# A change to a kernel

A Trainium2 kernel in raw Bass. Each change is traced through the code before it is run; then its result is given, and at the end why.

## The inputs

From the reference program:

~~~python
kernel_name = 'mk_conv_seq_d2_conv_nchw512_8b27bb'
~~~

The reference program's inputs, by name, type and shape:

~~~text
x: float32 [1, 512, 64, 64]
L0_conv_gn_w: float32 [512]
L0_conv_gn_b: float32 [512]
L0_conv_wq: float32 [512, 512]
L0_conv_bq: float32 [512]
L0_conv_wk: float32 [512, 512]
L0_conv_bk: float32 [512]
L0_conv_wv: float32 [512, 512]
L0_conv_bv: float32 [512]
L0_conv_wo: float32 [512, 512]
L0_conv_bo: float32 [512]
L1_conv_w_qkv: float32 [1536, 512]
L1_conv_w_dw: float32 [1536, 1, 5, 5]
L1_conv_w_pw: float32 [192, 8, 8]
L1_conv_w_proj: float32 [512, 1024]
L1_conv_bn_gamma: float32 [512]
L1_conv_bn_beta: float32 [512]
~~~

## The kernel

This version passes the check below. Parts that the changes do not touch are left out, as marked.

~~~python
from contextlib import ExitStack
import concourse.bass as bass
from concourse import mybir
F32 = mybir.dt.float32
F32R = mybir.dt.float32r
ALU = mybir.AluOpType
ACT = mybir.ActivationFunctionType
AX = mybir.AxisListType
P = 128
C = 512
IMG = 64
N = IMG * IMG
KC = C // P
BANK = 512
CHUNKS = N // BANK
GN_GROUP = 16
GN_EPS = 1e-6
HEADS = 16
HD = C // HEADS
SCALE = float(HD) ** -0.5
CREDIT = 8
def done(n):
    return n + CREDIT
class Scratch:
    def __init__(self, nc):
        self.qh = nc.dram_tensor("scratch_qh", (C, N), F32, kind="Internal").ap()
        self.ql = nc.dram_tensor("scratch_ql", (C, N), F32, kind="Internal").ap()
        self.kh = nc.dram_tensor("scratch_kh", (C, N), F32, kind="Internal").ap()
        self.kl = nc.dram_tensor("scratch_kl", (C, N), F32, kind="Internal").ap()
        self.num = nc.dram_tensor("scratch_num", (2, GROUPS, P, N), F32, kind="Internal").ap()
# ... lines 31 to 52 stand in the diff
        dev = sb("a_dev", [P, KC])
        spread = sb("a_spread", [P, KC])
        mean = sb("a_mean", [P, KC])
        rstd = sb("a_rstd", [P, KC])
# ... lines 57 to 61 left out
        bias = sb("a_bias", [P, 2, KC])
        ps = [ctx.enter_context(nc.psum_tensor(f"a_ps{i}", [P, BANK], F32)) for i in range(8)]
        x_in = [sem(f"a_x_in{n}") for n in range(CHUNKS)]
        par_in = sem("a_par_in")
        w_in = {r: sem(f"a_w_in_{r}") for r in "qkv"}
# ... lines 67 to 78 left out
        x_high = sem("a_x_high")
        x_low = sem("a_x_low")
        mm_done = sem("a_mm_done")
        high_done = sem("a_high_done")
        low_done = sem("a_low_done")
        v_done = sem("a_v_done")
        stored = [sem(f"a_stored_{r}") for r in "qk"]
        block = ctx.enter_context(nc.Block())
# ... lines 87 to 89 left out
        def _(sp):
            for n in range(CHUNKS):
                sp.dma_start(xs(n), x.rearrange("(k p) n -> p k n", p=P)[
                    :, :, n * BANK:(n + 1) * BANK]).then_inc(x_in[n], 16)
            sp.dma_start(par[:], chan).then_inc(par_in, 16)
            sp.dma_start(gmean[:], group_mean).then_inc(par_in, 16)
            sp.dma_start(bv_rows[:], bv.partition_broadcast(P)).then_inc(par_in, 16)
            for r, src in (("q", wqT), ("k", wkT), ("v", wvT)):
                sp.dma_start(w[r][:], src.rearrange("(k p) o -> p k o", p=P)).then_inc(w_in[r], 16)
            for n in range(CHUNKS):
                for r, (hi_d, lo_d) in enumerate(((scr.qh, scr.ql), (scr.kh, scr.kl))):
                    sp.wait_ge(low_done, n * 8 + 4 * r + 4)
                    for dst, src in ((hi_d, high), (lo_d, low)):
                        sp.dma_start(dst.rearrange("(k p) n -> p k n", p=P)[:, :, n * BANK:(n + 1) * BANK],
                                     src[:, r, :, :].bitcast(F32)).then_inc(stored[r], 16)
            for s in stored:
                sp.wait_ge(s, CHUNKS * 2 * 16)
        @block.vector
        def _(dve):
            links = 0
            def link(ins):
                nonlocal links
                links += 1
                ins.then_inc(stat, 1)
                dve.wait_ge(stat, links)
# ... lines 115 to 121 stand in the diff
                dve.wait_ge(x_in[n], 16)
                for k in range(KC):
                    last = dve.bn_stats(stats[:, k, n, :], v_tok[:, n * KC + k, :])
                if n == 2:
                    low_x(0)
# ... lines 127 to 131 left out
            def affine(norm):
                dve.sem_inc(moments, 1)
# ... lines 134 to 137 left out
                dve.tensor_tensor(spread[:], dev[:], mv[:, :, 1], ALU.add).then_inc(spread_ready, 1)
                dve.wait_ge(gsum, 2 * norm + 2)
                dve.tensor_scalar(var[:], ps[1][:, 0:KC], GN_EPS, None, ALU.add).then_inc(var_ready, 1)
# ... lines 141 to 166 left out
            dve.sem_inc(coef, 1)
            low_w("q", 0)
            for r in range(2):
                dve.wait_ge(shift_mm, r + 1)
                dve.tensor_tensor(bias[:, r, :], ps[6 + r][:, 0:KC], par[:, :, 2 + r], ALU.add).then_inc(bias_ready, 1)
# ... lines 172 to 176 left out
            for n in range(CHUNKS):
                if n + 1 < CHUNKS:
                    low_x(n + 1)
                for m in range(8):
                    r, t = m // 4, m % 4
# ... lines 182 to 196 stand in the diff
        def _(act):
# ... lines 198 to 204 stand in the diff
                for k in range(KC):
                    act.activation(w_hi[r][:, k, :], w[r][:, k, :], ACT.Identity,
                                   scale=aff[:, norm, 0, k:k + 1]).then_inc(w_high, 1)
            high_x(0)
# ... lines 209 to 215 left out
            high_w("k", 1)
            high_w("v", 1)
            for n in range(CHUNKS):
                if 2 <= n + 1 < CHUNKS:
# ... lines 220 to 232 stand in the diff
            pe.wait_ge(par_in, 16 * 3)
            for norm in range(2):
                pe.wait_ge(moments, norm + 1)
                pe.matmul(ps[0][:, 0:KC], gmean[:], mv[:, :, 0], start=True, stop=True).then_inc(gsum, 1)
                pe.wait_ge(spread_ready, norm + 1)
                pe.matmul(ps[1][:, 0:KC], gmean[:], spread[:], start=True, stop=True).then_inc(gsum, 1)
            pe.wait_ge(coef, 2)
            for r, name in enumerate("qk"):
                pe.wait_ge(w_in[name], 16)
                for t in range(KC):
                    for k in range(KC):
                        mm = pe.matmul(ps[6 + r][:, t:t + 1], w[name][:, k, t * P:(t + 1) * P], aff[:, r, 1, k:k + 1],
                                       start=(k == 0), stop=(k == KC - 1))
# ... lines 246 to 259 stand in the diff
                        pe.wait_ge(wide_ready, 1)
                        pe.wait_ge(low_done, 5)
                        for k in range(KC):
                            mm = pe.matmul(ps[4][:], wide[:, k, :], w["v"][:, k, :], start=(k == 0), stop=(k == KC - 1))
                        mm.then_inc(shift_mm, 1)
                    if n == 1 and m == 0:
                        pe.wait_ge(bias_ready, 3)
                    if m == 0:
                        pe.wait_ge(x_high, n + 1)
# ... lines 269 to 278 left out
                    if m == 0:
                        pe.wait_ge(x_low, n + 1)
                    for k in range(KC):
                        pe.matmul(ps[g % 8][:], *operands(hi, x_lo, k), start=False, stop=False)
                    if n == 0:
                        pe.wait_ge(w_low, (r + 1) * KC)
# ... lines 285 to 291 stand in the diff
    PAIRS = KT // 2
    HS = 2 * KT
    OCT = 8
    OCTS = KT // OCT
    ADDS = 5
    RAW = 7
    SUMS = 3 * HD
    FULL = SUMS + 2
    QT = UNIT // P
    MAXES = QT * CHUNKS
    RING = 4
    MAX_CREDIT = 16 * MAXES
    HEADS_PER_TURN = 4
# ... lines 305 to 307 left out
    PBUF = 2 * OCT
    QBUF = 4
    EARLY = 2
    PER_PAIR = MAXES // PAIRS
    AHEAD = MAXES + EARLY * PER_PAIR
    T_AT = PER_PAIR
    RUN = 2
    OUT_AT = 2 * RUN
    with ExitStack() as ctx:
        def sb(name, shape, dt=F32):
            return ctx.enter_context(nc.sbuf_tensor(name, shape, dt))
        def pb(name, shape):
            return ctx.enter_context(nc.psum_tensor(name, shape, F32))
        def sem(name):
# ... lines 322 to 342 stand in the diff
        shift_in = sem("b_shift_in")
        scored = sem("b_scored")
        exped = sem("b_exped")
        times_v_done = sem("b_times_v_done")
        pool_added = sem("b_pool_added")
        den_done = sem("b_den_done")
        max_mm = sem("b_max_mm")
        max_read = sem("b_max_read")
        top_ready = sem("b_top_ready")
        turned = sem("b_turned")
        shift_high = sem("b_shift_high")
        shift_low = sem("b_shift_low")
        out_read = sem("b_out_read")
        den_read = sem("b_den_read")
        out_stored = sem("b_out_stored")
        den_stored = sem("b_den_stored")
        counted = (*k_in, *q_in, v_in, shift_in, scored, exped, times_v_done, pool_added,
                   den_done, max_mm, max_read, top_ready, turned, shift_high, shift_low, out_read, den_read, out_stored,
# ... lines 361 to 367 stand in the diff
        for pair in range(PAIRS):
            USES += [("max", PER_PAIR * pair + n, pair) for n in range(PER_PAIR - 1)]
            if pair % (OCT // 2) == OCT // 2 - 1:
                USES.append(("den", pair // (OCT // 2), pair))
            USES.append(("max", PER_PAIR * pair + PER_PAIR - 1, pair))
# ... lines 373 to 376 left out
        START = [("max", m) for m in range(MAXES + T_AT)] + [("turn", 0)]
        START += [("max", m) for m in range(MAXES + T_AT, AHEAD)]
        def bank_of(c, kind, n):
            return (c + PLACE[kind, n]) % RING
        def start_bank(j):
            return (j - len(START)) % RING
        def await_read(eng, u, kind, n):
            if kind == "max":
                eng.wait_ge(max_read, maxima(AHEAD + u * MAXES + n + 1))
# ... lines 386 to 389 left out
        def await_start(eng, j):
            kind, n = START[j]
            if kind == "max":
                eng.wait_ge(max_read, maxima(n + 1))
            else:
                eng.wait_ge(shift_low, done(1))
        def bank_free(eng, u, kind, n):
            j = PLACE[kind, n] - RING
            while True:
                if j < 0:
                    if is_unit(u, 0):
                        return await_start(eng, j + len(START))
                    u, j = u - 1, j + len(USES)
                kind, n, pair = USES[j]
# ... lines 404 to 410 left out
        def maxima(n):
            return n + MAX_CREDIT
        def is_unit(u, n):
            return isinstance(u, int) and u == n
        def back(bank, n, period):
            return next(d for d in range(1, period) if bank((n - d) % period) == bank(n))
        def units(i):
            for place in range(TURN):
# ... lines 419 to 442 stand in the diff
                    at = c * UNIT + half * BANK
                    sp.dma_start(scr.att[:, head, :, at:at + BANK],
                                 outn[half * 2 * HD:(half + 1) * 2 * HD, :]).then_inc(out_stored, 16)
            def store_den(u, head, c, o):
                sp.wait_ge(den_read, done(u * OCTS + o + 1))
                for half in (1, 0):
                    at = c * UNIT + half * BANK
                    sp.dma_start(scr.att_den[head, o, :, at:at + BANK],
                                 outd[half * 2 * HD:(half + 1) * 2 * HD:HD, :]).then_inc(den_stored, 16)
            def load_x(part):
# ... lines 453 to 464 stand in the diff
                        old = (u - 1, head if c else head - 1, (c - 1) % UNITS)
                        store_den(*old, OCTS - 2)
# ... lines 467 to 475 stand in the diff
                        store_den(*old, OCTS - 1)
# ... lines 477 to 483 stand in the diff
            turn(TURNS - 1, False, True)
            store_den(ALL - 1, HEADS - 1, UNITS - 1, OCTS - 2)
            store(ALL - 1, HEADS - 1, UNITS - 1)
            store_den(ALL - 1, HEADS - 1, UNITS - 1, OCTS - 1)
# ... lines 488 to 490 left out
        def _(pool):
            def eight_steps(g, b):
                p = prob[:, b * OCT:(b + 1) * OCT, :]
                pool.wait_ge(den_done, done(g - 1))
                for s, tiles, before in ((0, (0, 1, 2, 3), 0), (1, (4, 5, 6), 3)):
                    acc = sums[:, b, s, :]
                    pool.wait_ge(exped, done((g * OCT + tiles[1] + 1) * 2))
                    pool.tensor_tensor(acc, p[:, tiles[0], :], p[:, tiles[1], :], ALU.add).then_inc(pool_added, 1)
                    for n, tile in enumerate(tiles[2:]):
                        pool.wait_ge(pool_added, done(g * ADDS + before + n + 1))
                        pool.wait_ge(exped, done((g * OCT + tile + 1) * 2))
                        pool.tensor_tensor(acc, acc, p[:, tile, :], ALU.add).then_inc(pool_added, 1)
            with pool.Fori(0, ALL * OCTS // 2) as j:
                for b in range(2):
                    eight_steps(j * 2 + b, b)
        def max_part(pair):
            n = (pair + EARLY) % PAIRS * PER_PAIR
# ... lines 508 to 522 stand in the diff
                pe.matmul(pscore[score_bank(hs)][:], kst[0:FULL, par, kt * P:(kt + 1) * P],
                          qst[0:FULL, b, at], start=True, stop=True).then_inc(scored, 1)
            def times_v(u, head, par, c, pair):
                if pair == 0:
                    pe.wait_ge(out_read, done(u))
                    if c == 0:
                        pe.wait_ge(v_in, done(head + 1))
                pe.wait_ge(exped, done(u * HS + (2 * pair + 2) * 2))
                for half in range(2):
                    for odd in range(2):
                        kt = 2 * pair + odd
                        row = (half * 2 + odd) * HD
                        mm = pe.matmul(pout[row:row + HD, :], vst[:, par, kt, :],
                                       prob[:, kt % PBUF, half * BANK:(half + 1) * BANK],
                                       start=(pair == 0), stop=(pair == PAIRS - 1))
                mm.then_inc(times_v_done, 1)
            def denominators(bank, u, o):
                pe.wait_ge(pool_added, done((u * OCTS + o + 1) * ADDS))
                pe.wait_ge(exped, done((u * OCTS + o + 1) * OCT * 2))
                for half in range(2):
                    for s in range(2):
                        row = (half * 2 + s) * HD
                        pe.matmul(pmax[bank][row:row + 1, :], ones[:],
                                  sums[:, o % 2, s, half * BANK:(half + 1) * BANK], start=True, stop=False)
                for half in range(2):
                    for s in range(2):
                        row, at = (half * 2 + s) * HD, s * (BANK // 2)
                        mm = pe.matmul(pmax[bank][row:row + 1, at:at + BANK // 2], ones[:],
# ... lines 551 to 567 stand in the diff
                    pe.wait_ge(shift_in, done((u + 1) * 32))
                    for pair in range(PAIRS):
                        ahead, products = max_part(pair)
                        target = place + ahead
                        if final and target >= TURN:
                            products = ()
                        t_par, t_buf = target // UNITS % 2, target % QBUF
                        if pair == PAIRS - EARLY and products:
                            pe.wait_ge(q_in[t_buf], done((i * (TURN // QBUF) + target // QBUF + 1) * 48))
                            if target % UNITS == 0:
                                pe.wait_ge(k_in[t_par], done((i * (HEADS_PER_TURN // 2) + target // UNITS // 2 + 1) * 48))
# ... lines 579 to 585 stand in the diff
                                one_maximum(part)
                        if pair % RUN == RUN - 1:
                            for old in range(pair - 2 * RUN + 1, pair - RUN + 1):
# ... lines 589 to 592 left out
                        if pair % (OCT // 2) == OCT // 2 - 1:
                            o = pair // (OCT // 2)
                            if o or behind:
                                bank_free(pe, u, "den", o)
                                denominators(bank_of(c, "den", o), u if o else u - 1, (o - 1) % OCTS)
# ... lines 598 to 604 stand in the diff
            turn(TURNS - 1, False, True)
            for pair in range(PAIRS - RUN, PAIRS):
                times_v(ALL - 1, HEADS - 1, 1, UNITS - 1, pair)
# ... lines 608 to 610 left out
        def _(act):
            def read_out(u):
                act.wait_ge(times_v_done, done((u + 1) * PAIRS))
                act.wait_ge(out_stored, done(u * 32))
                act.activation(outn[:], pout[:], ACT.Copy).then_inc(out_read, 1)
            def read_den(bank, u, o):
# ... lines 617 to 626 stand in the diff
            def unit(u, head, par, c, behind, values, shift):
                for kt in range(KT):
                    if kt % 2 == 0:
                        act.wait_ge(times_v_done, done(u * PAIRS + kt // 2 - PBUF // 2 + 1))
# ... lines 631 to 638 left out
                    if values and kt == OCT + OCT // 2:
                        act.wait_ge(times_v_done, done(head * UNITS * PAIRS))
                        copy_v(head + 1, 1 - par)
                    for half in range(2):
                        hs = 2 * kt + half
                        act.wait_ge(scored, done(u * HS + hs + 1))
                        act.activation(prob[:, kt % PBUF, half * BANK:(half + 1) * BANK],
# ... lines 646 to 658 stand in the diff
            turn(TURNS - 1, False, True)
            read_den(bank_of(UNITS - 1, "den", OCTS - 1), ALL - 1, OCTS - 2)
            read_out(ALL - 1)
# ... lines 662 to 690 stand in the diff
                        ahead, products = max_part(pair)
                        if final and place + ahead >= TURN:
# ... lines 693 to 704 stand in the diff
def stage_output(nc, x1, x_in, chan_o, woT, ident_d, scr):
    R2 = 0.5 ** 0.5
    RING = 3
    WIDE = N // 2
    with ExitStack() as ctx:
        def sb(name, shape, dt=F32):
            return ctx.enter_context(nc.sbuf_tensor(name, shape, dt))
        def pb(name):
            return ctx.enter_context(nc.psum_tensor(name, [P, BANK], F32))
        def sem(name):
            return ctx.enter_context(nc.semaphore(name))
        w = sb("c_w", [P, KC, C])
        w_hi = sb("c_w_hi", [P, KC, C], F32R)
        w_lo = sb("c_w_lo", [P, KC, C], F32R)
        bo = sb("c_bo", [P, KC])
        bor = sb("c_bor", [P, KC])
        ident = sb("c_ident", [P, P])
# ... lines 722 to 731 left out
        pout = [pb(f"c_pout{t}") for t in range(KC)]
# ... lines 733 to 748 left out
        mm_done = sem("c_mm_done")
        added = sem("c_added")
        block = ctx.enter_context(nc.Block())
        @block.sync
        def _(sp):
            for s in range(8):
                sp.dma_start(dens[:, s, :], scr.att_den[:, s // 2, s % 2, :].rearrange(
                    "h (a n) -> h a n", n=BANK)).then_inc(den_in, 16)
            sp.dma_start(ident[:], ident_d).then_inc(ident_in, 16)
            for n in range(CHUNKS):
                r, at = n % RING, slice(n * BANK, (n + 1) * BANK)
                if n >= RING:
                    sp.wait_ge(att_low, n - RING + 1)
                for s, dst in ((0, att), (1, odd)):
                    sp.dma_start(dst[:, r, :, :], scr.att[s].rearrange("(k h) d n -> (h d) k n", k=KC)[
                        :, :, at]).then_inc(att_in[r], 16)
                if n == 0:
                    sp.dma_start(w[:], woT.rearrange("(k p) o -> p k o", p=P)).then_inc(w_in, 16)
                    sp.dma_start(bo[:], chan_o).then_inc(w_in, 16)
# ... lines 768 to 799 left out
        def _(act):
            act.wait_ge(ident_in, 16)
            rows = ident[:].rearrange("p (h n) -> p n h", n=CHUNKS)
            for n in range(CHUNKS):
                act.activation(sel[:, n, :, :], rows[:, n, :].unsqueeze(2).to_broadcast([P, HEADS, HD]),
                               ACT.Copy).then_inc(selected, 1)
            act.wait_ge(w_in, 32)
            act.activation(w_hi[:], w[:], ACT.Copy).then_inc(w_high, 1)
            act.mul(bor[:], bo[:], R2).then_inc(bor_ready, 1)
            act.wait_ge(bor_ready, 1)
            act.wait_ge(x_in, 16 * 4)
            def scale(half):
                for k in range(KC):
                    at = x1[:, k, half * WIDE:(half + 1) * WIDE]
                    act.activation(at, at, ACT.Identity, bias=bor[:, k:k + 1], scale=R2).then_inc(scaled, 1)
            scale(0)
            for n in range(CHUNKS):
                act.wait_ge(divided, (n + 1) * KC)
                if n >= 2:
                    act.wait_ge(mm_done, (n - 1) * KC)
                act.activation(att_hi[:, n % 2, :, :], att[:, n % RING, :, :], ACT.Copy).then_inc(att_high, 1)
                if n == 1:
                    scale(1)
# ... lines 823 to 864 left out
ROLES = 3
GROUPS = C // P
# ... lines 867 to 869 left out
HPG = P // GH
EPS_ATT = 1e-15
def stage_linear(nc, w_all, dw_all, pw_all, mask_d, heads_d, ident_d, scr, x1):
    ALONE = 4
    SUPER = CHUNKS - ALONE
    TILES = GROUPS * ROLES
    TAPN = TAPS * TAPS
    SUB = BANK // P
    K, V, Q = range(ROLES)
    LAG = {K: 1, V: 1, Q: 2}
    RING = 6
    OUT_RING = 4
    QUAD = 4
    BLK = P // 4
# ... lines 884 to 896 left out
    number, before, latest = {}, {}, {}
    for s in range(STEPS):
        for kind in "xc":
# ... lines 900 to 930 left out
        def sb(name, shape, dt=F32):
            return ctx.enter_context(nc.sbuf_tensor(name, shape, dt))
        def pb(name):
            return ctx.enter_context(nc.psum_tensor(name, [P, BANK], F32))
        def sem(name):
            return ctx.enter_context(nc.semaphore(name))
# ... lines 937 to 954 left out
        ident = sb("d_ident", [P, P])
# ... lines 956 to 958 left out
        consts = sem("d_consts")
# ... lines 960 to 977 left out
        block = ctx.enter_context(nc.Block())
# ... lines 979 to 1259 left out
def stage_project(nc, wprojT, chan_bn, scr, x1, out):
# ... lines 1261 to 1263 left out
    with ExitStack() as ctx:
        def sb(name, shape, dt=F32):
            return ctx.enter_context(nc.sbuf_tensor(name, shape, dt))
        def sem(name):
            return ctx.enter_context(nc.semaphore(name))
        w = sb("f_w", [P, MS, C])
        par = sb("f_par", [P, KC, 2])
# ... lines 1271 to 1280 left out
        ps = [ctx.enter_context(nc.psum_tensor(f"f_ps{i}", [P, BANK], F32)) for i in range(8)]
# ... lines 1282 to 1285 left out
        mm_done = sem("f_mm_done")
# ... lines 1287 to 1295 left out
        block = ctx.enter_context(nc.Block())
# ... lines 1297 to 1324 left out
        def _(pe):
            pe.wait_ge(w_in, 32)
            with pe.Fori(0, CHUNKS // 2) as i:
                for b in range(2):
                    n = i * 2 + b
                    for t in range(KC):
                        if t == 0:
                            pe.wait_ge(divided, done(n * 2 + 2))
                        pe.wait_ge(copied, done(n * KC + t + 1 - 8))
                        for m in range(MS):
                            mm = pe.matmul(ps[b * KC + t][:], w[:, m, t * P:(t + 1) * P], num[:, b, m, :],
                                           start=(m == 0), stop=(m == MS - 1))
                        mm.then_inc(mm_done, 1)
        @block.scalar
        def _(act):
            with act.Fori(0, CHUNKS // 2) as i:
                for b in range(2):
                    n = i * 2 + b
                    for t in range(KC):
                        act.wait_ge(mm_done, done(n * KC + t + 1))
                        act.activation(proj[:, t, bass.ds(n * BANK, BANK)], ps[b * KC + t][:],
                                       ACT.Copy).then_inc(copied, 1)
            act.wait_ge(var_ready, 1)
            act.activation(sd[:], var[:], ACT.Sqrt).then_inc(root, 1)
            act.wait_ge(coef_ready, 1)
            for t in range(KC):
                for h in range(2):
                    at = proj[:, t, h * HALF:(h + 1) * HALF]
                    act.activation(at, at, ACT.Identity, bias=coef[:, 1, t:t + 1],
                                   scale=coef[:, 0, t:t + 1]).then_inc(scaled, 1)
        @block.vector
        def _(dve):
# ... lines 1357 to 1383 left out
            dve.tensor_scalar(var[:], mv[:, :, 1], BN_EPS, None, ALU.add).then_inc(var_ready, 1)
# ... lines 1385 to 1392 left out
            dve.tensor_tensor(coef[:, 1, :], par[:, :, 1], tmp[:], ALU.subtract).then_inc(coef_ready, 1)
            for t in range(KC):
                for h in range(2):
                    dve.wait_ge(scaled, t * 2 + h + 1)
                    at = slice(h * HALF, (h + 1) * HALF)
                    dve.tensor_tensor(proj[:, t, at], proj[:, t, at], x1[:, t, at], ALU.add).then_inc(summed, 1)
# ... lines 1399 to 1408 stand in the diff
def kernel(**inputs):
    import numpy as np
    import concourse.bacc as bacc
    from concourse.bass_utils import run_bass_kernel_spmd as run
# ... lines 1413 to 1441 left out
    for name, v in arrays.items():
        v = np.ascontiguousarray(v)
        ins[f"in_{name}"] = v
        args.append(nc.dram_tensor(f"in_{name}", v.shape, mybir.dt.from_np(v.dtype), kind="ExternalInput").ap())
# ... lines 1446 to 1449 left out
~~~

## The check

Each version is built for the chip and then run in the instruction-level simulator with its race detector on. The run must end, and the outputs must be finite and agree with the reference within bounds. A version can fail by a data race, a semaphore race, a deadlock, NaN or inf, wrong values, a read of memory that it has not written, or a refusal by the build. The simulator fills memory that was never written with NaN and refuses most reads of bytes that still belong to an earlier tile. The race detector takes semaphore waits and drains, with what follows from them, as order. Queue order serves between TensorE's matmuls and transposes, except in the row-tile case below; on another engine it does not order a compute instruction's write after an earlier compute instruction's read, whatever the distance. It also counts as data races, when nothing orders them, two engines on one PSUM bank and 32-partition quadrant, reads included; two matmuls from different row tiles of one tiling mode into one bank and quadrant; and two Pool instructions in which different Q7 cores both read or both write the same 16 partitions, the cores being counted from each operand's start partition. A wait on an engine's compute instruction covers its earlier compute instructions. Most reads of SBUF or PSUM bytes last written under another tensor's name are refused, padding included.

## Change 1, to the kernel above

~~~diff
--- before.py
+++ after.py
@@ -31,22 +31,35 @@
         self.rden = nc.dram_tensor("scratch_rden", (2 * GROUPS * HPG, N), F32, kind="Internal").ap()
         self.att = nc.dram_tensor("scratch_att", (2, HEADS, HD, N), F32, kind="Internal").ap()
         self.att_den = nc.dram_tensor("scratch_att_den", (HEADS, 4, 2, N), F32, kind="Internal").ap()
-def stage_qkv(nc, x, chan, wqT, wkT, wvT, bv, group_mean, scr, v_tok):
-    TILES = 12
+EARLY_V = 4
+LATE_V = (6, 7, 4, 5)
+class Room:
+    def __init__(self, nc, ctx):
+        def sb(name, shape, dt):
+            return ctx.enter_context(nc.sbuf_tensor(name, shape, dt, side="right"))
+        self.w_hi = sb("v_w_hi", [P, KC, C], F32R)
+        self.w_lo = sb("v_w_lo", [P, KC, C], F32R)
+        self.x_hi = sb("v_x_hi", [P, 2, KC, BANK], F32R)
+        self.x_lo = sb("v_x_lo", [P, 2, KC, BANK], F32R)
+        self.bv_rows = sb("v_bv_rows", [P, C], F32)
+def stage_qkv(nc, x, chan, wqT, wkT, wvT, bv, group_mean, scr, v_tok, room):
+    ORDER = [(n, m) for n in range(CHUNKS) for m in range(12 if n < EARLY_V else 8)]
+    NUMBER = {group: g for g, group in enumerate(ORDER)}
+    def groups_before(n):
+        return NUMBER[n, 0]
     with ExitStack() as ctx:
         def sb(name, shape, dt=F32):
             return ctx.enter_context(nc.sbuf_tensor(name, shape, dt))
         def sem(name):
             return ctx.enter_context(nc.semaphore(name))
         w = {r: sb(f"a_w{r}", [P, KC, C]) for r in "qkv"}
-        w_hi = {r: sb(f"a_w_hi_{r}", [P, KC, C], F32R) for r in "qkv"}
-        w_lo = {r: sb(f"a_w_lo_{r}", [P, KC, C], F32R) for r in "qkv"}
-        x_hi = sb("a_x_hi", [P, 2, KC, BANK], F32R)
-        x_lo = sb("a_x_lo", [P, 2, KC, BANK], F32R)
+        w_hi = {r: sb(f"a_w_hi_{r}", [P, KC, C], F32R) for r in "qk"}
+        w_lo = {r: sb(f"a_w_lo_{r}", [P, KC, C], F32R) for r in "qk"}
+        w_hi["v"], w_lo["v"] = room.w_hi, room.w_lo
+        x_hi, x_lo, bv_rows = room.x_hi, room.x_lo, room.bv_rows
         high = sb("a_high", [P, 2, 4, BANK], F32R)
         low = sb("a_low", [P, 2, 4, BANK], F32R)
         par = sb("a_par", [P, KC, 4])
-        bv_rows = sb("a_bv_rows", [P, C])
         gmean = sb("a_gmean", [P, P])
         stats = sb("a_stats", [P, KC, CHUNKS, 6])
         mv = sb("a_mv", [P, KC, 2])
@@ -115,7 +128,7 @@
             def low_x(n):
                 dve.wait_ge(x_high, n + 1)
                 if n >= 2:
-                    dve.wait_ge(mm_done, (n - 1) * TILES)
+                    dve.wait_ge(mm_done, groups_before(n - 1))
                 dve.tensor_tensor(x_lo[:, n % 2, :, :], xs(n), x_hi[:, n % 2, :, :].bitcast(F32),
                                   ALU.subtract).then_inc(x_low, 1)
             for n in range(CHUNKS):
@@ -182,15 +195,15 @@
                     dve.wait_ge(high_done, n * 8 + m + 1)
                     if t == 0 and n:
                         dve.wait_ge(stored[r], n * 32)
-                    dve.scalar_tensor_tensor(low[:, r, t, :], ps[(n * TILES + m) % 8][:], bias[:, r, t:t + 1],
+                    dve.scalar_tensor_tensor(low[:, r, t, :], ps[NUMBER[n, m] % 8][:], bias[:, r, t:t + 1],
                                              high[:, r, t, :].bitcast(F32), ALU.add,
                                              ALU.subtract).then_inc(low_done, 1)
                 if n == 0:
                     dve.wait_ge(shift_mm, 3)
                     link(dve.tensor_tensor(bv_rows[:], bv_rows[:], ps[4][:], ALU.add))
                     dve.sem_inc(bias_ready, 1)
-                for t in range(4):
-                    g = n * TILES + 8 + t
+                for t in range(4 if n < EARLY_V else 0):
+                    g = NUMBER[n, 8 + t]
                     dve.wait_ge(mm_done, g + 1)
                     dve.tensor_tensor(v_tok[:, n * 4 + t, :], ps[g % 8][:], bv_rows[:], ALU.add).then_inc(v_done, 1)
         @block.scalar
@@ -198,7 +211,7 @@
             def high_x(n):
                 act.wait_ge(x_in[n], 16)
                 if n >= 2:
-                    act.wait_ge(mm_done, (n - 1) * TILES)
+                    act.wait_ge(mm_done, groups_before(n - 1))
                 act.activation(x_hi[:, n % 2, :, :], xs(n), ACT.Copy).then_inc(x_high, 1)
             def high_w(r, norm):
                 act.wait_ge(w_in[r], 16)
@@ -220,13 +233,13 @@
                     high_x(n + 1)
                 for m in range(8):
                     r, t = m // 4, m % 4
-                    act.wait_ge(mm_done, n * TILES + m + 1)
+                    act.wait_ge(mm_done, NUMBER[n, m] + 1)
                     if n == 0:
                         act.wait_ge(bias_ready, r + 1)
                     elif t == 0:
                         act.wait_ge(stored[r], n * 32)
                         act.wait_ge(low_done, n * 8)
-                    act.activation(high[:, r, t, :], ps[(n * TILES + m) % 8][:], ACT.Identity,
+                    act.activation(high[:, r, t, :], ps[NUMBER[n, m] % 8][:], ACT.Identity,
                                    bias=bias[:, r, t:t + 1]).then_inc(high_done, 1)
         @block.tensor
         def _(pe):
@@ -246,14 +259,14 @@
                 mm.then_inc(shift_mm, 1)
             for n in range(CHUNKS):
                 b = n % 2
-                for m in range(TILES):
-                    g, r, t = n * TILES + m, m // 4, m % 4
-                    if m >= 8:
-                        pe.wait_ge(low_done, n * 8 + m - 8 + 1)
-                    elif n and m < 4:
-                        pe.wait_ge(low_done, (n - 1) * 8 + m + 4 + 1)
-                    elif n:
-                        pe.wait_ge(v_done, (n - 1) * 4 + m - 4 + 1)
+                for m in range(12 if n < EARLY_V else 8):
+                    g, r, t = NUMBER[n, m], m // 4, m % 4
+                    if g >= 8:
+                        old_n, old_m = ORDER[g - 8]
+                        if old_m < 8:
+                            pe.wait_ge(low_done, old_n * 8 + old_m + 1)
+                        else:
+                            pe.wait_ge(v_done, old_n * 4 + old_m - 8 + 1)
                     elif m >= 6:
                         pe.wait_ge(bias_ready, m - 6 + 1)
                     if n == 0 and m == 8:
@@ -285,7 +298,7 @@
                     for k in range(KC):
                         mm = pe.matmul(ps[g % 8][:], *operands(lo, x_hi, k), start=False, stop=(k == KC - 1))
                     mm.then_inc(mm_done, 1)
-def stage_attention(nc, x, scr, v_tok, x1, x_in, ident_d):
+def stage_attention(nc, x, scr, v_tok, x1, x_in, ident_d, room, room_stack):
     UNIT = 1024
     UNITS = N // UNIT
     KT = N // P
@@ -322,21 +335,21 @@
             return ctx.enter_context(nc.semaphore(name))
         kst = sb("b_kst", [P, 2, N], F32R)
         qst = sb("b_qst", [P, QBUF, UNIT], F32R)
-        vst = sb("b_vst", [P, 2, KT, HD])
-        prob = sb("b_prob", [P, PBUF, UNIT])
-        sums = sb("b_sums", [P, 2, 2, UNIT])
         ones = sb("b_ones", [P, 1])
         mx = sb("b_mx", [P, 2, QT, CHUNKS])
         mtop = sb("b_mtop", [P, QT])
         mhigh = sb("b_mhigh", [QT, P], F32R)
         mlow = sb("b_mlow", [QT, P], F32R)
-        outn = sb("b_outn", [P, BANK])
-        outd = sb("b_outd", [P, BANK])
         ident = sb("b_ident", [P, P])
         pscore = [pb(f"b_pscore{i}", [P, BANK]) for i in range(3)]
         pmax = [pb(f"b_pmax{i}", [P, BANK]) for i in range(RING)]
         pout = pb("b_pout", [P, BANK])
         consts = sem("b_consts")
+        filled = sem("b_filled")
+        x_high = sem("b_x_high")
+        x_low = sem("b_x_low")
+        v_mm = sem("b_v_mm")
+        v_added = sem("b_v_added")
         k_in = [sem(f"b_k_in{i}") for i in range(2)]
         q_in = [sem(f"b_q_in{i}") for i in range(QBUF)]
         v_in = sem("b_v_in")
@@ -361,7 +374,6 @@
                    den_stored)
         heads = {n: a.rearrange("(h d) n -> h d n", d=HD) for n, a in
                  (("qh", scr.qh), ("ql", scr.ql), ("kh", scr.kh), ("kl", scr.kl))}
-        block = ctx.enter_context(nc.Block())
         def score_bank(hs):
             return 1 if hs == HS - 1 else hs % 3
         USES = []
@@ -419,24 +431,145 @@
                 number, c = divmod(place, UNITS)
                 head = i * HEADS_PER_TURN + number
                 yield head * UNITS + c, head, number % 2, c, place
+        def load_k(sp, head, par):
+            for row, name in ((0, "kh"), (HD, "kl"), (2 * HD, "kh")):
+                sp.dma_start(kst[row:row + HD, par, :].bitcast(F32), heads[name][head]).then_inc(k_in[par], 16)
+        def load_q(sp, head, c, b):
+            for row, name in ((0, "qh"), (HD, "qh"), (2 * HD, "ql")):
+                sp.dma_start(qst[row:row + HD, b, :].bitcast(F32),
+                             heads[name][head, :, c * UNIT:(c + 1) * UNIT]).then_inc(q_in[b], 16)
+        def load_shift(sp, u, b):
+            sp.wait_ge(shift_low, done(u + 1))
+            for half, row in ((0, mhigh), (1, mlow)):
+                sp.dma_start(qst[SUMS + half:SUMS + half + 1, b, :].bitcast(F32).rearrange(
+                    "o (t j) -> o t j", j=P),
+                    row[:].bitcast(F32)).then_inc(shift_in, 16)
+        def max_product(pe, bank, m, par, b):
+            t, j = m // CHUNKS, m % CHUNKS
+            pe.matmul(pmax[bank][:], qst[0:SUMS, b, t * P:(t + 1) * P],
+                      kst[0:SUMS, par, j * BANK:(j + 1) * BANK], start=True,
+                      stop=True).then_inc(max_mm, 1)
+        def transpose_shift(pe, bank, u):
+            pe.wait_ge(top_ready, done(u + 1))
+            pe.transpose(pmax[bank][0:QT, 0:P], mtop[:], ident[:]).then_inc(turned, 1)
+        def high_shift(act, bank, u):
+            act.wait_ge(turned, done(u + 1))
+            act.wait_ge(shift_in, done(u * 32))
+            act.activation(mhigh[:], pmax[bank][0:QT, 0:P], ACT.Copy, scale=-1.0).then_inc(shift_high, 1)
+        def read_max(dve, bank, u, m, b):
+            t, j = m // CHUNKS, m % CHUNKS
+            dve.wait_ge(max_mm, maxima(u * MAXES + m + 1))
+            dve.tensor_reduce(mx[:, b, t, j:j + 1], pmax[bank][:], AX.X, ALU.max).then_inc(max_read, 1)
+        def top(dve, u, b):
+            dve.wait_ge(max_read, maxima((u + 1) * MAXES))
+            dve.wait_ge(turned, done(u))
+            dve.tensor_reduce(mtop[:], mx[:, b], AX.X, ALU.max).then_inc(top_ready, 1)
+        def low_shift(dve, bank, u):
+            dve.wait_ge(shift_high, done(u + 1))
+            dve.wait_ge(shift_in, done(u * 32))
+            dve.scalar_tensor_tensor(mlow[:], pmax[bank][0:QT, 0:P], -1.0, mhigh[:].bitcast(F32),
+                                     ALU.mult, ALU.subtract).then_inc(shift_low, 1)
+        LATE = [(n, t) for n in LATE_V for t in range(4)]
+        PARTS = 3
+        FIRST_AT = 4 * PARTS
+        uses_behind = {p: [] for p in range(len(LATE) * PARTS)}
+        for j in range(len(START)):
+            uses_behind[min(FIRST_AT + j // 2, len(LATE) * PARTS - 1)].append(j)
+        v_banks = (*pscore, pout)
+        def late_x(n):
+            return v_tok[:, n * KC:(n + 1) * KC, :]
+        with nc.Block() as block:
+            @block.sync
+            def _(sp):
+                for s in counted:
+                    sp.sem_inc(s, MAX_CREDIT if s in (max_mm, max_read) else CREDIT)
+                load_k(sp, 0, 0)
+                load_q(sp, 0, 0, 0)
+                load_q(sp, 0, 1, 1)
+                sp.dma_start(ident[:], ident_d).then_inc(consts, 16)
+                load_k(sp, 1, 1)
+                load_q(sp, 0, 2, 2)
+                load_shift(sp, 0, 0)
+            @block.gpsimd
+            def _(pool):
+                pool.memset(ones[:], 1.0).then_inc(filled, 1)
+                for par in range(2):
+                    pool.wait_ge(filled, par + 1)
+                    pool.memset(kst[SUMS:P, par, :].bitcast(F32), 1.0).then_inc(filled, 1)
+            @block.tensor
+            def _(pe):
+                def use(j):
+                    kind, n = START[j]
+                    if j == 0:
+                        pe.wait_ge(q_in[0], done(48))
+                        pe.wait_ge(k_in[0], done(48))
+                    if j == MAXES:
+                        pe.wait_ge(q_in[1], done(48))
+                    if j >= RING:
+                        await_start(pe, j - RING)
+                    if kind == "turn":
+                        pe.wait_ge(consts, 16)
+                        pe.wait_ge(filled, 3)
+                        transpose_shift(pe, start_bank(j), 0)
+                    else:
+                        max_product(pe, start_bank(j), n % MAXES, 0, n // MAXES)
+                for g, (n, t) in enumerate(LATE):
+                    if g >= 4:
+                        pe.wait_ge(v_added, g - 4 + 1)
+                    if g >= 8 and t == 0:
+                        pe.wait_ge(x_high, g // 4 - 1)
+                        pe.wait_ge(x_low, g // 4 - 1)
+                    at = slice(t * P, (t + 1) * P)
+                    terms = ((room.x_hi, room.w_hi), (room.x_lo, room.w_hi), (room.x_hi, room.w_lo))
+                    for part, (image, weight) in enumerate(terms):
+                        for k in range(KC):
+                            mm = pe.matmul(v_banks[g % 4][:], image[:, n % 2, k, at], weight[:, k, :],
+                                           start=(part == 0 and k == 0), stop=(part == 2 and k == KC - 1))
+                        if part == 2:
+                            mm.then_inc(v_mm, 1)
+                        for j in uses_behind[g * PARTS + part]:
+                            use(j)
+            @block.scalar
+            def _(act):
+                for late in range(2):
+                    n = LATE_V[2 + late]
+                    act.wait_ge(v_mm, 4 * (late + 1))
+                    act.activation(room.x_hi[:, n % 2, :, :], late_x(n), ACT.Copy).then_inc(x_high, 1)
+                high_shift(act, start_bank(MAXES + T_AT), 0)
+            @block.vector
+            def _(dve):
+                def low_x(late):
+                    n = LATE_V[2 + late]
+                    dve.wait_ge(x_high, late + 1)
+                    dve.tensor_tensor(room.x_lo[:, n % 2, :, :], late_x(n), room.x_hi[:, n % 2, :, :].bitcast(F32),
+                                      ALU.subtract).then_inc(x_low, 1)
+                def read_use(j):
+                    kind, n = START[j]
+                    if j == MAXES:
+                        top(dve, 0, 0)
+                    if kind == "max":
+                        read_max(dve, start_bank(j), n // MAXES, n % MAXES, n // MAXES)
+                    if j == MAXES + T_AT + 1:
+                        low_shift(dve, start_bank(MAXES + T_AT), 0)
+                for g, (n, t) in enumerate(LATE):
+                    if g in (5, 9):
+                        low_x(g // 4 - 1)
+                    for part in range(PARTS):
+                        if part == 2:
+                            dve.wait_ge(v_mm, g + 1)
+                            dve.tensor_tensor(v_tok[:, n * 4 + t, :], v_banks[g % 4][:], room.bv_rows[:],
+                                              ALU.add).then_inc(v_added, 1)
+                        for j in uses_behind[g * PARTS + part]:
+                            read_use(j)
+        room_stack.close()
+        vst = sb("b_vst", [P, 2, KT, HD])
+        prob = sb("b_prob", [P, PBUF, UNIT])
+        sums = sb("b_sums", [P, 2, 2, UNIT])
+        outn = sb("b_outn", [P, BANK])
+        outd = sb("b_outd", [P, BANK])
+        block = ctx.enter_context(nc.Block())
         @block.sync
         def _(sp):
-            for s in counted:
-                sp.sem_inc(s, MAX_CREDIT if s in (max_mm, max_read) else CREDIT)
-            sp.dma_start(ident[:], ident_d).then_inc(consts, 16)
-            def load_k(head, par):
-                for row, name in ((0, "kh"), (HD, "kl"), (2 * HD, "kh")):
-                    sp.dma_start(kst[row:row + HD, par, :].bitcast(F32), heads[name][head]).then_inc(k_in[par], 16)
-            def load_q(head, c, b):
-                for row, name in ((0, "qh"), (HD, "qh"), (2 * HD, "ql")):
-                    sp.dma_start(qst[row:row + HD, b, :].bitcast(F32),
-                                 heads[name][head, :, c * UNIT:(c + 1) * UNIT]).then_inc(q_in[b], 16)
-            def load_shift(u, b):
-                sp.wait_ge(shift_low, done(u + 1))
-                for half, row in ((0, mhigh), (1, mlow)):
-                    sp.dma_start(qst[SUMS + half:SUMS + half + 1, b, :].bitcast(F32).rearrange(
-                        "o (t j) -> o t j", j=P),
-                        row[:].bitcast(F32)).then_inc(shift_in, 16)
             def store(u, head, c):
                 sp.wait_ge(out_read, done(u + 1))
                 for half in (1, 0):
@@ -453,12 +586,6 @@
                 sp.wait_ge(v_in, done(HEADS))
                 at = slice(part * UNIT, (part + 1) * UNIT)
                 sp.dma_start(x1[:, :, at], x.rearrange("(k p) n -> p k n", p=P)[:, :, at]).then_inc(x_in, 16)
-            load_k(0, 0)
-            load_q(0, 0, 0)
-            load_q(0, 1, 1)
-            load_k(1, 1)
-            load_q(0, 2, 2)
-            load_shift(0, 0)
             def turn(i, first, final):
                 for u, head, par, c, place in units(i):
                     if not (first and place == 0):
@@ -467,9 +594,9 @@
                         store(*old)
                     sp.wait_ge(scored, done(u * HS))
                     if not (final and place + 3 >= TURN):
-                        load_q(i * HEADS_PER_TURN + (place + 3) // UNITS, (place + 3) % UNITS, (place + 3) % QBUF)
+                        load_q(sp, i * HEADS_PER_TURN + (place + 3) // UNITS, (place + 3) % UNITS, (place + 3) % QBUF)
                     if c == 0 and not (first and place == 0) and not (final and place == TURN - UNITS):
-                        load_k(head + 1, 1 - par)
+                        load_k(sp, head + 1, 1 - par)
                     if final and TURN - 6 <= place < TURN - 2:
                         load_x(place - (TURN - 6))
                     if not (first and place == 0):
@@ -477,7 +604,7 @@
                     for o in range(OCTS - 2):
                         store_den(u, head, c, o)
                     if not (final and place == TURN - 1):
-                        load_shift(u + 1, (place + 1) % QBUF)
+                        load_shift(sp, u + 1, (place + 1) % QBUF)
             turn(0, True, False)
             with sp.Fori(1, TURNS - 1) as i:
                 turn(i, False, False)
@@ -508,15 +635,6 @@
             return (1 if pair < PAIRS - EARLY else 2), range(n, n + PER_PAIR)
         @block.tensor
         def _(pe):
-            pe.wait_ge(consts, 16 + 3)
-            def max_product(bank, m, par, b):
-                t, j = m // CHUNKS, m % CHUNKS
-                pe.matmul(pmax[bank][:], qst[0:SUMS, b, t * P:(t + 1) * P],
-                          kst[0:SUMS, par, j * BANK:(j + 1) * BANK], start=True,
-                          stop=True).then_inc(max_mm, 1)
-            def transpose_shift(bank, u):
-                pe.wait_ge(top_ready, done(u + 1))
-                pe.transpose(pmax[bank][0:QT, 0:P], mtop[:], ident[:]).then_inc(turned, 1)
             def scores(u, hs, par, b):
                 kt, at = hs // 2, slice(hs % 2 * BANK, (hs % 2 + 1) * BANK)
                 pe.wait_ge(exped, done(u * HS + hs - back(score_bank, hs, HS) + 1))
@@ -551,17 +669,6 @@
                                        prob[:, o % 2 * OCT + RAW, half * BANK + at:half * BANK + at + BANK // 2],
                                        start=False, stop=True)
                 mm.then_inc(den_done, 1)
-            pe.wait_ge(q_in[0], done(48))
-            pe.wait_ge(k_in[0], done(48))
-            for j, (kind, n) in enumerate(START):
-                if j == MAXES:
-                    pe.wait_ge(q_in[1], done(48))
-                if j >= RING:
-                    await_start(pe, j - RING)
-                if kind == "turn":
-                    transpose_shift(start_bank(j), 0)
-                else:
-                    max_product(start_bank(j), n % MAXES, 0, n // MAXES)
             def turn(i, first, final):
                 for u, head, par, c, place in units(i):
                     behind = not (first and place == 0)
@@ -579,7 +686,7 @@
                         def one_maximum(n):
                             if products:
                                 bank_free(pe, u, "max", PER_PAIR * pair + n)
-                                max_product(bank_of(c, "max", PER_PAIR * pair + n), products[n], t_par, t_buf)
+                                max_product(pe, bank_of(c, "max", PER_PAIR * pair + n), products[n], t_par, t_buf)
                         for part in range(4):
                             scores(u, 4 * pair + part, par, place % QBUF)
                             if part < 3:
@@ -598,7 +705,7 @@
                         one_maximum(3)
                         if pair == PAIRS - EARLY and not (final and place == TURN - 1):
                             bank_free(pe, u, "turn", 0)
-                            transpose_shift(bank_of(c, "turn", 0), u + 1)
+                            transpose_shift(pe, bank_of(c, "turn", 0), u + 1)
             turn(0, True, False)
             with pe.Fori(1, TURNS - 1) as i:
                 turn(i, False, False)
@@ -617,10 +724,6 @@
                 act.wait_ge(den_done, done(u * OCTS + o + 1))
                 act.wait_ge(den_stored, done((u * OCTS + o) * 32))
                 act.activation(outd[:], pmax[bank][:], ACT.Copy).then_inc(den_read, 1)
-            def high_shift(bank, u):
-                act.wait_ge(turned, done(u + 1))
-                act.wait_ge(shift_in, done(u * 32))
-                act.activation(mhigh[:], pmax[bank][0:QT, 0:P], ACT.Copy, scale=-1.0).then_inc(shift_high, 1)
             def copy_v(head, par):
                 act.activation(vst[:, par, :, :], v_tok[:, :, bass.ds(head * HD, HD)],
                                ACT.Copy).then_inc(v_in, 1)
@@ -646,13 +749,12 @@
                                        pscore[score_bank(hs)][:], ACT.Exp,
                                        scale=SCALE).then_inc(exped, 1)
                     if shift and kt == 2 * (PAIRS - EARLY) + 1:
-                        high_shift(bank_of(c, "turn", 0), u + 1)
+                        high_shift(act, bank_of(c, "turn", 0), u + 1)
             def turn(i, first, final):
                 for u, head, par, c, place in units(i):
                     unit(u, head, par, c, not (first and place == 0),
                          c == 1 and not (final and place // UNITS == HEADS_PER_TURN - 1), not (final and place == TURN - 1))
             copy_v(0, 0)
-            high_shift(start_bank(MAXES + T_AT), 0)
             turn(0, True, False)
             with act.Fori(1, TURNS - 1) as i:
                 turn(i, False, False)
@@ -662,29 +764,6 @@
             read_den(bank_of(0, "den", 0), ALL - 1, OCTS - 1)
         @block.vector
         def _(dve):
-            def read_max(bank, u, m, b):
-                t, j = m // CHUNKS, m % CHUNKS
-                dve.wait_ge(max_mm, maxima(u * MAXES + m + 1))
-                dve.tensor_reduce(mx[:, b, t, j:j + 1], pmax[bank][:], AX.X, ALU.max).then_inc(max_read, 1)
-            def top(u, b):
-                dve.wait_ge(max_read, maxima((u + 1) * MAXES))
-                dve.wait_ge(turned, done(u))
-                dve.tensor_reduce(mtop[:], mx[:, b], AX.X, ALU.max).then_inc(top_ready, 1)
-            def low_shift(bank, u):
-                dve.wait_ge(shift_high, done(u + 1))
-                dve.wait_ge(shift_in, done(u * 32))
-                dve.scalar_tensor_tensor(mlow[:], pmax[bank][0:QT, 0:P], -1.0, mhigh[:].bitcast(F32),
-                                         ALU.mult, ALU.subtract).then_inc(shift_low, 1)
-            dve.memset(ones[:], 1.0).then_inc(consts, 1)
-            for par in range(2):
-                dve.memset(kst[SUMS:P, par, :].bitcast(F32), 1.0).then_inc(consts, 1)
-            for j, (kind, n) in enumerate(START):
-                if j == MAXES:
-                    top(0, 0)
-                if kind == "max":
-                    read_max(start_bank(j), n // MAXES, n % MAXES, n // MAXES)
-                if j == MAXES + T_AT + 1:
-                    low_shift(start_bank(MAXES + T_AT), 0)
             def turn(i, final):
                 for u, head, par, c, place in units(i):
                     for pair in range(PAIRS):
@@ -693,12 +772,12 @@
                             products = ()
                         shift = not (final and place == TURN - 1)
                         if pair == PAIRS - EARLY and shift:
-                            top(u + 1, (place + 1) % 2)
+                            top(dve, u + 1, (place + 1) % 2)
                         for n in range(PER_PAIR):
                             if products:
-                                read_max(bank_of(c, "max", PER_PAIR * pair + n), u + ahead, products[n], (place + ahead) % 2)
+                                read_max(dve, bank_of(c, "max", PER_PAIR * pair + n), u + ahead, products[n], (place + ahead) % 2)
                             if n == 0 and pair == PAIRS - EARLY + 1 and shift:
-                                low_shift(bank_of(c, "turn", 0), u + 1)
+                                low_shift(dve, bank_of(c, "turn", 0), u + 1)
             with dve.Fori(0, TURNS - 1) as i:
                 turn(i, False)
             turn(TURNS - 1, True)
@@ -1399,10 +1478,12 @@
 def conv_seq(nc, x, chan, wqT, wkT, wvT, bv, bo, woT, w_all, dw_all, pw_all, wprojT, chan_bn,
              group_mean, mask, hmask, ident, out):
     scr = Scratch(nc)
-    with nc.sbuf_tensor("v_tok", [P, N // P, C], F32) as v_tok, nc.semaphore("x_in") as x_in:
+    with ExitStack() as ctx, nc.sbuf_tensor("v_tok", [P, N // P, C], F32) as v_tok, nc.semaphore("x_in") as x_in:
         x1 = v_tok[:].rearrange("p (k a) c -> p k (a c)", k=KC)
-        stage_qkv(nc, x, chan, wqT, wkT, wvT, bv, group_mean, scr, v_tok)
-        stage_attention(nc, x, scr, v_tok, x1, x_in, ident)
+        room_stack = ctx.enter_context(ExitStack())
+        room = Room(nc, room_stack)
+        stage_qkv(nc, x, chan, wqT, wkT, wvT, bv, group_mean, scr, v_tok, room)
+        stage_attention(nc, x, scr, v_tok, x1, x_in, ident, room, room_stack)
         stage_output(nc, x1, x_in, bo, woT, ident, scr)
         stage_linear(nc, w_all, dw_all, pw_all, mask, hmask, ident, scr, x1)
         stage_project(nc, wprojT, chan_bn, scr, x1, out)
~~~

### Trace

1. The hunks, in order.
 - `Room`: five right-side tensors, `w_hi`/`w_lo` 8 KiB each, `x_hi`/`x_lo` 16 KiB each, `bv_rows` 2 KiB (per partition).
 - `stage_qkv`: `ORDER`/`NUMBER` replace `n * TILES + m`; chunks 4 to 7 lose their V groups; `a_w_hi_v`, `a_w_lo_v`, `a_x_hi`, `a_x_lo`, `a_bv_rows` become `Room` tensors.
 - `low_x`, `high_x`, the q/k readers, the V adds and PE's bank waits are renumbered.
 - `stage_attention`: new semaphores `filled`, `x_high`, `x_low`, `v_mm`, `v_added`; helpers take the engine as argument.
 - A first Block does the late V groups and the START maxima; then `room_stack.close()`; then `vst`, `prob`, `sums`, `outn`, `outd`, and a second Block.
 - The memsets of `ones` and `kst[SUMS:P]` move from Vector to Pool; call sites are updated; `conv_seq` makes the room.

2. qkv numbering. Chunks 0 to 3 hold 12 groups and 4 to 7 hold 8, in all 48 + 32 = 80. `groups_before(n - 1)` is `NUMBER[n-1, 0]`, the count through chunk n-2. For n = 2 this is 12, as before; for n = 6 it is `NUMBER[5,0]` = 56, which covers chunk 4, the last user of slot 0. For n = 7 it is 64, covering chunk 5. The x_hi and x_lo slots are therefore released correctly.

3. Can a PSUM bank be rewritten before its reader is done? PE at g ≥ 8 looks up `ORDER[g - 8]`.
 - g = 8 is (0,8), old (0,0), `low_done` 1.
 - g = 12 is (1,0), old (0,4), `low_done` 5. The bias matmul in `ps[4]` came between, and `pe.wait_ge(bias_ready, 3)` at n = 1, m = 0 covers Vector's read of it.
 - g = 16 is (1,4), old (0,8), `v_done` 1.
 - g = 48 is (4,0), old (3,4), `low_done` 29; g = 52, old (3,8), `v_done` 13.
 - g = 56 is (5,0), old (4,0), `low_done` 33; g = 79 is (7,7), old (6,7), `low_done` 56.
 Vector's low pass waits on `high_done`, so `low_done` covers ScalarE's read too. Groups 0 to 7 keep the `bias_ready` wait at m = 6, 7.

4. Can the shorter chunks deadlock in qkv? In loop n Vector first runs `low_x(n + 1)`, which needs all matmuls of chunk n-1. Those need at most the low passes of chunk n-2 when n-1 ≥ 5, and low passes of chunk n-1 or earlier otherwise. All were issued by Vector in earlier loops. ScalarE's `high_x(n + 1)` has the same condition, and its high passes of n-1 come earlier in its queue. No cycle.

5. What must survive into attention? x lives in `v_tok`: `bn_stats` reads `v_tok[:, n * KC + k, :]`, and early V writes only indices 0 to 15. Chunks 4 to 7 occupy 16 to 31, so they remain x. Slots 0 and 1 of x_hi/x_lo last hold chunks 6 and 7, which `LATE_V = (6, 7, 4, 5)` uses first. The V weights and the completed `bv_rows` are finished during chunk 0, whose V groups wait for `w_low`. All keep one name in both stages. Data needs the end of qkv's Block to order engines; the passing kernel's `v_tok` hand-over to `copy_v(0, 0)`, which carries no semaphore, shows that the Block end gives it.

6. Late V, first to last group. g = 0..3 use chunk 6 in banks `pscore[0..2]`, `pout`. At g = 4 PE waits `v_added` 1, so bank 0 was read. Each group accumulates 12 matmuls with `start` on the first only. The START matmuls issued between its parts go to `pmax`, which are other banks, so no `has_written` bits are cleared; the Trainium skill's PSUM page states that the clear covers only the written bank. Operands are x (stationary) by weight, giving tokens by 512 channels, one bank.

7. Is x_hi slot 0 overwritten while chunk 6 is being read? ScalarE waits `v_mm` 4, the last matmul of chunk 6, then writes chunk 4. Vector's `low_x(0)` at g = 5 waits `x_high` 1, so x_lo slot 0 is free by the same chain. For chunk 5 the values are `v_mm` 8 and `x_high` 2. PE at g = 8 waits `x_high` 1 and `x_low` 1; at g = 12 it waits 2 and 2.

8. Does a V add destroy x before it is read? At g = 8 Vector writes `v_tok[:, 16, :]`. It waits `v_mm` 9, behind PE's waits for `x_high` 1 and `x_low` 1. Those are the completions of both readers of chunk 4, so the write after read on Vector's own queue has a semaphore path. For g = 12 the path goes through 2 and 2.

9. START schedule. QT = 8, MAXES = 64, PER_PAIR = 4, AHEAD = 72, T_AT = 4, so 73 entries: maxima 0..67, the turn at j = 68, maxima 68..71. `uses_behind` puts j = 0, 1 behind part 12 (g = 4), j = 64, 65 behind part 44, 68, 69 behind 46, and 70, 71, 72 behind 47, the last part. None falls outside the dictionary.

10. Can PE and Vector block each other? Both walk the same parts. PE at j waits for j-4, which Vector reads no later than two parts earlier. Vector at part p waits only for PE's work at p or earlier, since the V add stands after the parts' matmuls and before their uses on both. At j = 64 `top` waits 64 reads, all earlier on Vector. At j = 69 Vector reads its maximum and runs `low_shift`, needing `high_shift`, needing PE's turn at 68. PE's j = 72 waits `shift_low` 9, given at part 46. ScalarE reaches `high_shift` after two x_hi copies that need only `v_mm` 4 and 8. No cycle.

11. Do the maxima have their operands? j = 0 waits `q_in[0]` and `k_in[0]` at 56 (8 credit + 48); j = 64 waits `q_in[1]`. The removed `consts` wait of 19 becomes `consts` 16 for `ident` and `filled` 3, both before the transpose. Before that, `max_product` reads `kst[0:96]`, which the memset does not touch. The score matmuls reading rows 96, 97 and the `ones` matmuls come later on PE.

12. Pool memsets. `ones` starts at partition 0 and `kst[SUMS:P]` at 96, so by the check's counting different cores write partitions 96 to 127. `pool.wait_ge(filled, par + 1)` stands before each `kst` memset: value 1, then 2. The check counts two such Pool writes as a data race when nothing orders them; the completion wait between them is there. SBUF memset is a listed Pool operation.

13. Space. First Block: v_tok 64, room 50, kst 32, qst 16, about 162 KiB plus small tensors. After the close: 64 + 48 + 8 + 64 + 16 + 4 = 204 KiB = 208896 bytes. Adding `ones` 4, `mx` 512, `mtop` 32, `mhigh` 512, `mlow` 512, `ident` 512 makes 210980 of about 212992. The tensors are the same set as before the change, and the right side is empty by then. qkv also holds the same bytes as before. `room_stack` is closed early and then again empty by `ctx`.

14. Reuse of the room's bytes. The exponentials and the writes of `sums`, `outn` and `outd` reuse them in the second Block; the last readers are PE's g = 15 matmuls and Vector's read of `bv_rows`, in the first. The Block boundary orders them, as between stages. The DMAs still in flight there (`load_k(1)`, `load_q(2)`, the shift) touch only `kst`, `qst`, `mhigh`, `mlow`, and their semaphores are awaited later.

15. Counters across Blocks. SP gives `counted` its credit once; the new semaphores are outside it and use plain values. The printed calls of the changed helpers carry the engine argument. Lines left out of `stage_qkv` could still name its removed `TILES`; nothing printed there does.

16. Forecast. No fault was found. The riskiest new access is Vector's in-place V write over x chunks 4 and 5, closed by `pe.wait_ge(x_low, g // 4 - 1)` ahead of `v_mm`; next is the reuse of the room, closed by the Block boundary. The change should pass.

Verdict before the run: it passes the check (chance of passing: 85 in 100).

### Result

The version passed the check.

## Why change 1 passed

A near version failed with a data race:

~~~text
RaceCondition: Serialization hazard (Pool instruction with Q7 core 6 writing SBUF partitions 96-111 then Pool instruction with Q7 core 0 writing SBUF partitions 96-111): the earlier instruction is Pool instruction #5 and engine Pool is only synchronized with Pool instructions through #4 when the current instruction issues; two Q7 cores both reading, or both writing, the same 16 SBUF partitions at the same time can corrupt data and hang the Pool engine (seen on trn2 hardware). Make the Pool engine wait for the earlier instruction's completion before it issues the current one.
Earlier instruction:
[cut]
~~~

From that version to this one:

~~~diff
--- before.py
+++ after.py
@@ -346,4 +346,5 @@
         pout = pb("b_pout", [P, BANK])
         consts = sem("b_consts")
+        filled = sem("b_filled")
         x_high = sem("b_x_high")
         x_low = sem("b_x_low")
@@ -492,7 +493,8 @@
             @block.gpsimd
             def _(pool):
-                pool.memset(ones[:], 1.0).then_inc(consts, 1)
+                pool.memset(ones[:], 1.0).then_inc(filled, 1)
                 for par in range(2):
-                    pool.memset(kst[SUMS:P, par, :].bitcast(F32), 1.0).then_inc(consts, 1)
+                    pool.wait_ge(filled, par + 1)
+                    pool.memset(kst[SUMS:P, par, :].bitcast(F32), 1.0).then_inc(filled, 1)
             @block.tensor
             def _(pe):
@@ -507,5 +509,6 @@
                         await_start(pe, j - RING)
                     if kind == "turn":
-                        pe.wait_ge(consts, 16 + 3)
+                        pe.wait_ge(consts, 16)
+                        pe.wait_ge(filled, 3)
                         transpose_shift(pe, start_bank(j), 0)
                     else:
~~~

The place most easily broken is the Pool block that takes over the memsets from Vector. `ones` starts at partition 0 and covers 128 partitions; `kst[SUMS:P, par, :]` starts at SUMS = 96 and covers 32. Pool's cores are counted from the operand's start partition, so partitions 96-111 are written by core 6 in the first memset and by core 0 in the next. The counting is stated in the check and the hazard in the message; the GPSIMD page adds that consecutive Pool instructions are no barrier between cores, and it asks for a wait on the producer's completion where one core reads what another wrote.

`pool.wait_ge(filled, par + 1)` gives that wait: 1 before the first `kst` memset, 2 before the second. A private `filled` makes the count unambiguous, since `consts` also receives 16 from the `ident` DMA.

The near version issued the memsets with no wait and raised `consts`; its message names core 6 then core 0 on partitions 96-111, which in this block can only be `ones`, from partition 0, followed by a `kst` memset, from 96. PE's `consts` 16 + 3 became `consts` 16 and `filled` 3. In the earlier passing kernel the same memsets ran on `dve`, which has no Q7 cores.

On a chip. No chip run of this version is shown, and a pass in the simulator leaves that open.

The trace in hindsight. The forecast was right. Step 12 decided it: different start partitions, different cores, and a wait before each `kst` memset. Step 10 is false in "no later than two parts earlier": `FIRST_AT + j // 2` is 48 for j = 72, which `min` cuts to part 47, and j - 4 = 68 is at part 46, one part earlier; the ordering argument still holds. Step 4 is false in "at most the low passes": the matmuls of chunks 1 to 4 also wait on `v_done` for V adds of the chunk before, which Vector issued in earlier loops too, so there is still no cycle. Step 5 rested the hand-over between Blocks on the passing kernel's `copy_v(0, 0)`, and step 14 reused it; the pass settles that for the simulator. Step 15 left open whether unseen lines name `TILES`; the build passing settles it. Step 13's total, 210980 bytes, agrees when recounted.

To carry over. When memsets move to Pool, compare the start partitions of their operands, not only of consecutive ones: where they differ and the partitions overlap, check for a wait that covers the earlier instruction's completion, or a drain, before the later one.
